# First raw-Bass version of the fused window-recurrence, MLP and top-2 expert block: a five-engine software pipeline with hand-placed semaphores and split float32r matmuls

A Trainium2 kernel in raw Bass, reviewed for correctness before it was run.

## The reference

~~~python
import numpy as np
import jax
import jax.numpy as jnp
def _softmax(x, axis=-1):
    return jax.nn.softmax(x, axis=axis)
def _gelu(x):
    return jax.nn.gelu(x, approximate=True)
def _silu(x):
    return jax.nn.silu(x)
def _sigmoid(x):
    return jax.nn.sigmoid(x)
def _layernorm(x, axis=-1, eps=1e-05):
    m = jnp.mean(x, axis=axis, keepdims=True)
    v = jnp.var(x, axis=axis, keepdims=True)
    return (x - m) / jnp.sqrt(v + eps)
def _scatter_add(tgt, idx, src, axis=0):
    return tgt.at[idx].add(src)
def _segment_sum(src, seg, n):
    return jax.ops.segment_sum(src, seg, n)
kernel_name = 'mk_metaformer_d1_conv_nhwc384_r4_dcdbd2'
def setup_inputs(seed: int=0):
    np.random.seed(seed)
    _w = jnp.asarray
    def _rec_inputs():
        import jax
        import jax.numpy as jnp
        _gk = jax.random.key(seed)
        x = -0.000357 + 1 * jax.random.normal(jax.random.fold_in(_gk, 1), (16, 56, 56, 96), jnp.float32)
        return x
    x = _rec_inputs()
    def _L0_conv_setup():
        import jax, jax.numpy as jnp
        import numpy as np
        WS = 7
        EPS = 1e-05
        def _ln(x, w, b):
            mu = jnp.mean(x, axis=-1, keepdims=True)
            var = jnp.mean((x - mu) ** 2, axis=-1, keepdims=True)
            return (x - mu) / jnp.sqrt(var + EPS) * w + b
        def _mamba(xw, A, Bm, Cm):
            xB = xw @ Bm
            xs = jnp.swapaxes(xB, 0, 1)
            def step(h, xb):
                h = xb + h @ A
                return (h, h)
            h0 = jnp.zeros_like(xs[0])
            _, hs = jax.lax.scan(step, h0, xs)
            h = jnp.swapaxes(hs, 0, 1)
            return h @ Cm
        key = jax.random.key(seed)
        ks = jax.random.split(key, 12)
        dim = 96
        hid = 4 * dim
        s = 1.0 / np.sqrt(dim)
        d = {}
        d['x'] = jax.random.normal(ks[0], (16, 56, 56, dim), jnp.float32)
        d['A'] = jax.random.normal(ks[1], (dim, dim), jnp.float32) * (1.0 / dim)
        d['Bm'] = jax.random.normal(ks[2], (dim, dim), jnp.float32) * s
        d['Cm'] = jax.random.normal(ks[3], (dim, dim), jnp.float32) * s
        d['ln1_w'] = jnp.ones((dim,), jnp.float32)
        d['ln1_b'] = jnp.zeros((dim,), jnp.float32)
        d['ln2_w'] = jnp.ones((dim,), jnp.float32)
        d['ln2_b'] = jnp.zeros((dim,), jnp.float32)
        d['W1'] = jax.random.normal(ks[4], (dim, hid), jnp.float32) * s
        d['b1'] = jnp.zeros((hid,), jnp.float32)
        d['W2'] = jax.random.normal(ks[5], (hid, dim), jnp.float32) * (1.0 / np.sqrt(hid))
        d['b2'] = jnp.zeros((dim,), jnp.float32)
        return d
    _L0_conv_all = _L0_conv_setup()
    _L0_conv_in = {k: v for k, v in _L0_conv_all.items() if k in ('A', 'Bm', 'Cm', 'ln1_w', 'ln1_b', 'ln2_w', 'ln2_b', 'W1', 'b1', 'W2', 'b2')}
    del _L0_conv_all
    def _L0_ffn_setup():
        import jax, jax.numpy as jnp
        import numpy as np
        NUM_EXPERTS = 4
        TOP_K = 2
        DIM = 96
        HID = 4 * DIM
        key = jax.random.key(seed)
        ks = jax.random.split(key, 5)
        B, S = (16, 512)
        scale_in = 1.0 / np.sqrt(DIM)
        scale_hid = 1.0 / np.sqrt(HID)
        return {'x': jax.random.normal(ks[0], (B, S, DIM), dtype=jnp.float32), 'gate_w': jax.random.normal(ks[1], (DIM, NUM_EXPERTS), dtype=jnp.float32) * scale_in, 'gate_b': jnp.zeros((NUM_EXPERTS,), dtype=jnp.float32), 'w1': jax.random.normal(ks[2], (NUM_EXPERTS, DIM, HID), dtype=jnp.float32) * scale_in, 'b1': jnp.zeros((NUM_EXPERTS, HID), dtype=jnp.float32), 'w2': jax.random.normal(ks[3], (NUM_EXPERTS, HID, DIM), dtype=jnp.float32) * scale_hid, 'b2': jnp.zeros((NUM_EXPERTS, DIM), dtype=jnp.float32)}
    _L0_ffn_all = _L0_ffn_setup()
    _L0_ffn_in = {k: v for k, v in _L0_ffn_all.items() if k in ('gate_w', 'gate_b', 'w1', 'b1', 'w2', 'b2')}
    del _L0_ffn_all
    return {'x': x, 'L0_conv_A': _L0_conv_in['A'], 'L0_conv_Bm': _L0_conv_in['Bm'], 'L0_conv_Cm': _L0_conv_in['Cm'], 'L0_conv_ln1_w': _L0_conv_in['ln1_w'], 'L0_conv_ln1_b': _L0_conv_in['ln1_b'], 'L0_conv_ln2_w': _L0_conv_in['ln2_w'], 'L0_conv_ln2_b': _L0_conv_in['ln2_b'], 'L0_conv_W1': _L0_conv_in['W1'], 'L0_conv_b1': _L0_conv_in['b1'], 'L0_conv_W2': _L0_conv_in['W2'], 'L0_conv_b2': _L0_conv_in['b2'], 'L0_ffn_gate_w': _L0_ffn_in['gate_w'], 'L0_ffn_gate_b': _L0_ffn_in['gate_b'], 'L0_ffn_w1': _L0_ffn_in['w1'], 'L0_ffn_b1': _L0_ffn_in['b1'], 'L0_ffn_w2': _L0_ffn_in['w2'], 'L0_ffn_b2': _L0_ffn_in['b2']}
def reference(x, L0_conv_A, L0_conv_Bm, L0_conv_Cm, L0_conv_ln1_w, L0_conv_ln1_b, L0_conv_ln2_w, L0_conv_ln2_b, L0_conv_W1, L0_conv_b1, L0_conv_W2, L0_conv_b2, L0_ffn_gate_w, L0_ffn_gate_b, L0_ffn_w1, L0_ffn_b1, L0_ffn_w2, L0_ffn_b2):
    import jax
    import jax.numpy as jnp
    def _L0_conv_ref(x, A, Bm, Cm, ln1_w, ln1_b, ln2_w, ln2_b, W1, b1, W2, b2):
        import jax, jax.numpy as jnp
        import numpy as np
        WS = 7
        EPS = 1e-05
        def _ln(x, w, b):
            mu = jnp.mean(x, axis=-1, keepdims=True)
            var = jnp.mean((x - mu) ** 2, axis=-1, keepdims=True)
            return (x - mu) / jnp.sqrt(var + EPS) * w + b
        def _mamba(xw, A, Bm, Cm):
            xB = xw @ Bm
            xs = jnp.swapaxes(xB, 0, 1)
            def step(h, xb):
                h = xb + h @ A
                return (h, h)
            h0 = jnp.zeros_like(xs[0])
            _, hs = jax.lax.scan(step, h0, xs)
            h = jnp.swapaxes(hs, 0, 1)
            return h @ Cm
        Bn, H, W, C = x.shape
        ws = WS
        w = x.reshape(Bn, H // ws, ws, W // ws, ws, C)
        w = w.transpose(0, 1, 3, 2, 4, 5).reshape(-1, ws * ws, C)
        w = _ln(w, ln1_w, ln1_b)
        w = _mamba(w, A, Bm, Cm)
        xr = w.reshape(Bn, H // ws, W // ws, ws, ws, C)
        xr = xr.transpose(0, 1, 3, 2, 4, 5).reshape(Bn, H, W, C)
        y = _ln(xr, ln2_w, ln2_b)
        y = jax.nn.gelu(y @ W1 + b1, approximate=False) @ W2 + b2
        return xr + y
    def _L0_ffn_ref(x, gate_w, gate_b, w1, b1, w2, b2):
        import jax, jax.numpy as jnp
        import numpy as np
        NUM_EXPERTS = 4
        TOP_K = 2
        DIM = 96
        HID = 4 * DIM
        scores = jnp.einsum('bsd,de->bse', x, gate_w) + gate_b
        probs = jax.nn.softmax(scores, axis=-1)
        topk_vals, topk_idx = jax.lax.top_k(probs, TOP_K)
        mask = jnp.sum(jax.nn.one_hot(topk_idx, NUM_EXPERTS, dtype=probs.dtype), axis=-2)
        masked = probs * mask
        masked = masked / (jnp.sum(masked, axis=-1, keepdims=True) + 1e-09)
        h = jax.nn.gelu(jnp.einsum('bsd,edh->ebsh', x, w1) + b1[:, None, None, :], approximate=False)
        y = jnp.einsum('ebsh,ehd->ebsd', h, w2) + b2[:, None, None, :]
        out = jnp.einsum('bse,ebsd->bsd', masked, y)
        return out
    def _gn(v, G=32, eps=1e-05):
        B_, H_, W_, C_ = v.shape
        g = v.reshape(B_, H_, W_, G, C_ // G)
        m = jnp.mean(g, axis=(1, 2, 4), keepdims=True)
        s = jnp.var(g, axis=(1, 2, 4), keepdims=True)
        return ((g - m) / jnp.sqrt(s + eps)).reshape(v.shape)
    def _ln_c(v, eps=1e-06):
        m = jnp.mean(v, axis=-1, keepdims=True)
        s = jnp.var(v, axis=-1, keepdims=True)
        return (v - m) / jnp.sqrt(s + eps)
    def _ln_t(v, eps=1e-05):
        m = jnp.mean(v, axis=-1, keepdims=True)
        s = jnp.var(v, axis=-1, keepdims=True)
        return (v - m) / jnp.sqrt(s + eps)
    def _to_tokens(v):
        B_, H_, W_, C_ = v.shape
        return v.reshape(B_, H_ * W_, C_)
    def _from_tokens(t, like):
        return t.reshape(like.shape)
    x = x + _L0_conv_ref(_ln_c(x), L0_conv_A, L0_conv_Bm, L0_conv_Cm, L0_conv_ln1_w, L0_conv_ln1_b, L0_conv_ln2_w, L0_conv_ln2_b, L0_conv_W1, L0_conv_b1, L0_conv_W2, L0_conv_b2)
    t = _to_tokens(x)
    t = t + _L0_ffn_ref(_ln_t(t), L0_ffn_gate_w, L0_ffn_gate_b, L0_ffn_w1, L0_ffn_b1, L0_ffn_w2, L0_ffn_b2)
    x = _from_tokens(t, x)
    return x
_drawn_inputs = setup_inputs
def setup_inputs(seed=0):
    import zlib
    import numpy as np
    out = dict(_drawn_inputs(seed))
    spreads = {'L0_conv_ln1_w': (1.0, 0.2),
     'L0_conv_ln1_b': (0.0, 0.1),
     'L0_conv_ln2_w': (1.0, 0.2),
     'L0_conv_ln2_b': (0.0, 0.1),
     'L0_conv_b1': (0.0, 0.1),
     'L0_conv_b2': (0.0, 0.1),
     'L0_ffn_gate_b': (0.0, 0.1),
     'L0_ffn_b1': (0.0, 0.1),
     'L0_ffn_b2': (0.0, 0.1)}
    factors = {}
    for name, (base, spread) in spreads.items():
        noise = np.random.default_rng([zlib.crc32(name.encode()), seed]).standard_normal(out[name].shape)
        drawn = base * np.exp(spread * noise) if base else spread * noise
        out[name] = jnp.asarray(drawn.astype(out[name].dtype))
    for name, factor in factors.items():
        out[name] = (out[name] * factor).astype(out[name].dtype)
    return out
~~~

## The kernel

A first version; none has passed the check yet.

The kernel treats each of the 49 in-window positions as a tile of 1024 windows by 96 channels and carries the recurrence from tile to tile. In one period it overlaps the first layernorm of tile p+3, the recurrence of p+2, the MLP and gate of p+1 and the experts of p. Every large product is split into float32r high and low parts, so three fast matmuls come close to fp32. All ordering is by monotone semaphores, with edge periods unrolled and the middle 44 in a per-engine `Fori`.

~~~python
from contextlib import ExitStack
import concourse.bass as bass
from concourse import mybir
F32 = mybir.dt.float32
F32R = mybir.dt.float32r
ALU = mybir.AluOpType
ACT = mybir.ActivationFunctionType
AX_X = mybir.AxisListType.X
P = 128
WIN = 7
TILES = WIN * WIN
SUBS = 8
C = 96
TOK = SUBS * P
BANK = 512
HID = 384
KB = HID // P
EXPERTS = 4
SLOTS = KB * (1 + EXPERTS)
KR = C + 2
EPS_C, EPS_1, EPS_T = 1e-6, 1e-5, 1e-5
COL_B, COL_W1, COL_E = 0, C, C + HID
COL_G = COL_E + EXPERTS * HID
WCOLS = COL_G + 2 * EXPERTS
HI_ON_ACT = (0, 2, 4, 6, 8, 10, 12, 14)
HI_ON_DVE = tuple(s for s in range(SLOTS) if s not in HI_ON_ACT)
GATE_STEPS = 14
LN_STEPS = 4
MOMENT_STEPS = 3
class Period:
    def __init__(self, p, par=None):
        self.number = isinstance(p, int)
        self.p = p
        self.par = p % 2 if par is None else par
        has = lambda t: not self.number or 0 <= t < TILES
        self.final = has(p - 1)
        self.experts = has(p)
        self.mlp = has(p + 1)
        self.recur = has(p + 2)
        self.first_ln = has(p + 3)
    def next(self):
        return Period(self.p + 1, 1 - self.par) if not self.number else Period(self.p + 1)
    def has_unit(self, s):
        return self.mlp if s < KB else self.experts
    def unit(self, s):
        if self.number and self.p < 0:
            return s
        if self.number and self.p == TILES - 1:
            return KB + SLOTS * self.p - KB + s
        return SLOTS * self.p + KB + s
    def up_buf(self, s):
        if self.number and self.p == TILES - 1:
            return self.unit(s) % 2
        return (KB + SLOTS * self.par + s) % 2
    def before(self, s, slots):
        mlp, here = sum(x < KB for x in slots), sum(x < s for x in slots)
        if self.number and self.p < 0:
            return here
        if self.number and self.p == TILES - 1:
            return len(slots) * self.p + here
        return len(slots) * self.p + mlp + here
    def group(self, g):
        if self.number and self.p < 0:
            return 0
        if self.number and self.p == TILES - 1:
            return 5 * self.p + g
        return 5 * self.p + 1 + g
    def last_group(self):
        if self.number and self.p == TILES:
            return 5 * (self.p - 1) + EXPERTS
        return 5 * self.p
def periods(eng):
    for p in range(-3, 1):
        yield Period(p)
    with eng.Fori(1, TILES - 5, 2) as p:
        yield Period(p, 1)
        yield Period(p + 1, 0)
    for p in range(TILES - 4, TILES + 1):
        yield Period(p)
def build_program(nc, x, A, Bm, Cm, ln1_w, ln1_b, ln2_w, ln2_b, W1, b1, W2, b2,
                  gate_w, gate_b, ew1, eb1, ew2, eb2, out):
    ctx = ExitStack()
    def sb(name, shape, dt=F32):
        return ctx.enter_context(nc.sbuf_tensor(name, shape, dt))
    def sem(name):
        return ctx.enter_context(nc.semaphore(name))
    with ctx:
        up_ps = ctx.enter_context(nc.psum_tensor("up_ps", [P, 2, TOK], F32))
        y_ps = ctx.enter_context(nc.psum_tensor("y_ps", [P, TOK], F32))
        misc = ctx.enter_context(nc.psum_tensor("misc", [P, TOK], F32))
        misc_tok = misc[:, :].rearrange("p (b n) -> p b n", b=2)[:, :, 0:4 * C]
        w_raw = sb("w_raw", [C, COL_G + EXPERTS])
        w_sc = sb("w_sc", [C, COL_E])
        w_hi = sb("w_hi", [KR, WCOLS], F32R)
        w_lo = sb("w_lo", [C, WCOLS], F32R)
        b_row = sb("b_row", [1, WCOLS])
        b_hi = sb("b_hi", [1, WCOLS], F32R)
        b_lo = sb("b_lo", [1, WCOLS], F32R)
        b1_row = sb("b1_row", [1, HID])
        a_raw = sb("a_raw", [C, 2, C])
        a_hi = sb("a_hi", [C, 2, C], F32R)
        a_lo = sb("a_lo", [C, 2, C], F32R)
        d_raw = sb("d_raw", [P, SLOTS, C])
        d_hi = sb("d_hi", [P, SLOTS, C], F32R)
        d_lo = sb("d_lo", [P, SLOTS, C], F32R)
        b2_col = sb("b2_col", [C, 1 + EXPERTS])
        ln_col = sb("ln_col", [C, 4])
        ident = sb("ident", [P, P])
        neg_half = sb("neg_half", [P, SUBS])
        euler = sb("euler", [P, SUBS * EXPERTS])
        before = sb("before", [P, EXPERTS, EXPERTS])
        x_in = sb("x_in", [P, 2, SUBS, C])
        x_n = sb("x_n", [P, SUBS, C])
        xr = sb("xr", [P, SUBS, C])
        xr_n = sb("xr_n", [P, SUBS, C])
        x_xr = sb("x_xr", [P, SUBS, C])
        acc = sb("acc", [P, 2, SUBS, C])
        acc_n = sb("acc_n", [P, SUBS, C])
        weighted = sb("weighted", [P, SUBS, C])
        out_sb = sb("out_sb", [P, 2, SUBS, C])
        stats = sb("stats", [P, 3, SUBS, 6])
        apart = sb("apart", [P, 3, SUBS])
        mean2 = sb("mean2", [P, 3, SUBS])
        sq_dev = sb("sq_dev", [P, 3, SUBS])
        neg_mean = sb("neg_mean", [P, 3, SUBS])
        var_eps = sb("var_eps", [P, 3, SUBS])
        rstd = sb("rstd", [P, 3, SUBS])
        x_hi = sb("x_hi", [KR, TOK], F32R)
        x_lo = sb("x_lo", [C, TOK], F32R)
        h_hi = sb("h_hi", [C, TOK], F32R)
        h_lo = sb("h_lo", [C, TOK], F32R)
        y_hi = sb("y_hi", [KR, TOK], F32R)
        y_lo = sb("y_lo", [C, TOK], F32R)
        t_hi = sb("t_hi", [KR, 2, TOK], F32R)
        t_lo = sb("t_lo", [C, 2, TOK], F32R)
        g = sb("g", [P, 3, TOK])
        g_hi = sb("g_hi", [P, 3, TOK], F32R)
        g_lo = sb("g_lo", [P, 3, TOK], F32R)
        y_sb = sb("y_sb", [C, TOK])
        score = sb("score", [P, SUBS, EXPERTS])
        top = sb("top", [P, SUBS])
        below = sb("below", [P, SUBS, EXPERTS])
        ex = sb("ex", [P, SUBS, EXPERTS])
        more = sb("more", [P, SUBS, EXPERTS, EXPERTS])
        same = sb("same", [P, SUBS, EXPERTS, EXPERTS])
        rank = sb("rank", [P, SUBS, EXPERTS])
        kept = sb("kept", [P, SUBS, EXPERTS])
        sum_all = sb("sum_all", [P, SUBS])
        sum_kept = sb("sum_kept", [P, SUBS])
        denom = sb("denom", [P, SUBS])
        inv = sb("inv", [P, SUBS])
        weight = sb("weight", [P, 2, SUBS, EXPERTS])
        w_loaded = sem("w_loaded")
        bias_rows = sem("bias_rows")
        x_loaded = [sem("x_loaded0"), sem("x_loaded1")]
        stored = [sem("stored0"), sem("stored1")]
        const_step = sem("const_step")
        prep = sem("prep")
        rows_set = sem("rows_set")
        bias_sums = sem("bias_sums")
        up_done, down_done = sem("up_done"), sem("down_done")
        x_turned, xr_turned, acc_turned = sem("x_turned"), sem("xr_turned"), sem("acc_turned")
        h_summed, xr_summed, scored = sem("h_summed"), sem("xr_summed"), sem("scored")
        y_turned = sem("y_turned")
        gelu_done, act_hi_done, y_copied = sem("gelu_done"), sem("act_hi_done"), sem("y_copied")
        x_hi_ok, h_hi_ok, y_hi_ok, t_hi_ok = sem("x_hi_ok"), sem("h_hi_ok"), sem("y_hi_ok"), sem("t_hi_ok")
        xr_copied = sem("xr_copied")
        dve_hi_done, lo_done = sem("dve_hi_done"), sem("lo_done")
        x_lo_ok, h_lo_ok, y_lo_ok, t_lo_ok = sem("x_lo_ok"), sem("h_lo_ok"), sem("y_lo_ok"), sem("t_lo_ok")
        stats_ok = [sem(f"stats_ok{k}") for k in range(3)]
        moments_ok = [sem(f"moments_ok{k}") for k in range(3)]
        x_xr_ok, x2_ok = sem("x_xr_ok"), sem("x2_ok")
        weighted_ok, summed = sem("weighted_ok"), sem("summed")
        gate_step = sem("gate_step")
        ln_step = [sem(f"ln_step{k}") for k in range(3)]
        normed = [sem(f"normed{k}") for k in range(3)]
        ex_ok = sem("ex_ok")
        W_PARTS = 18
        CONSTS = 8
        block = ctx.enter_context(nc.Block())
        @block.sync
        def _(sp):
            def load(t, par):
                sp.dma_start(x_in[:, par, :, :].rearrange("p s c -> p (s c)"), x[t, :, :]).then_inc(x_loaded[par], 16)
            def store(t, par):
                sp.wait_ge(summed, EXPERTS * t + EXPERTS)
                sp.dma_start(out[t, :, :], out_sb[:, par, :, :].rearrange("p s c -> p (s c)")).then_inc(stored[par], 16)
            def reload(t, par):
                sp.wait_ge(x_xr_ok, t - 1)
                load(t, par)
            load(0, 0)
            load(1, 1)
            for t in (2, 3, 4):
                reload(t, t % 2)
            with sp.Fori(1, TILES - 5, 2) as p:
                store(p - 1, 0)
                reload(p + 4, 1)
                store(p, 1)
                reload(p + 5, 0)
            for t in range(TILES - 5, TILES):
                store(t, t % 2)
            sp.wait_ge(stored[0], 16 * ((TILES + 1) // 2))
            sp.wait_ge(stored[1], 16 * (TILES // 2))
        @block.gpsimd
        def _(pool):
            pool.memset(ident[:, :], 0.0).then_inc(const_step, 1)
            pool.wait_ge(const_step, 1)
            pool.affine_select(out=ident[:, :], in_=ident[:, :], compare_op=ALU.not_equal, fill=1.0,
                               base=0, pattern=[[-1, P]], channel_multiplier=1).then_inc(const_step, 1)
            pool.memset(neg_half[:, :], -0.5).then_inc(const_step, 1)
            pool.memset(euler[:, :], 2.718281828459045).then_inc(const_step, 1)
            pool.memset(before[:, :, :], 0.0).then_inc(const_step, 1)
            pool.wait_ge(const_step, 5)
            for i in range(1, EXPERTS):
                pool.memset(before[:, i, 0:i], 1.0).then_inc(const_step, 1)
            pool.wait_ge(const_step, CONSTS)
            def per_token(ap):
                return ap.unsqueeze(2).to_broadcast([P, SUBS, C])
            def normalise(k, t, src, dst, turned, scale, eps):
                pool.wait_ge(moments_ok[k], t + 1)
                pool.tensor_tensor(neg_mean[:, k, :], mean2[:, k, :], neg_half[:, :], ALU.mult).then_inc(ln_step[k], 1)
                pool.tensor_scalar(var_eps[:, k, :], sq_dev[:, k, :], scale / C, eps, ALU.mult, ALU.add).then_inc(ln_step[k], 1)
                pool.wait_ge(ln_step[k], LN_STEPS * t + 2)
                pool.tensor_tensor(rstd[:, k, :], var_eps[:, k, :], neg_half[:, :], ALU.pow).then_inc(ln_step[k], 1)
                if not (isinstance(t, int) and t == 0):
                    pool.wait_ge(turned, t)
                pool.tensor_tensor(dst[:, :, :], src, per_token(neg_mean[:, k, :]), ALU.add).then_inc(ln_step[k], 1)
                pool.wait_ge(ln_step[k], LN_STEPS * t + 4)
                pool.tensor_tensor(dst[:, :, :], dst[:, :, :], per_token(rstd[:, k, :]), ALU.mult).then_inc(normed[k], 1)
            for q in periods(pool):
                if q.mlp:
                    normalise(2, q.p + 1, acc[:, 1 - q.par, :, :], acc_n, acc_turned, 1.0, EPS_T)
                if q.first_ln:
                    normalise(0, q.p + 3, x_in[:, 1 - q.par, :, :], x_n, x_turned, 1.0 + EPS_1, EPS_C * EPS_1)
                if q.recur:
                    normalise(1, q.p + 2, xr[:, :, :], xr_n, xr_turned, 1.0, EPS_1)
                if q.mlp:
                    t = q.p + 1
                    pool.wait_ge(gate_step, GATE_STEPS * t + 3)
                    pool.tensor_tensor(ex[:, :, :].rearrange("p s e -> p (s e)"), euler[:, :],
                                       below[:, :, :].rearrange("p s e -> p (s e)"), ALU.pow).then_inc(ex_ok, 1)
        @block.scalar
        def _(act):
            act.dma_start(w_raw[:, COL_B:COL_W1], Bm[:, :]).then_inc(w_loaded, 16)
            act.dma_start(w_raw[:, COL_W1:COL_E], W1[:, :]).then_inc(w_loaded, 16)
            act.dma_start(w_raw[:, COL_E:COL_G].rearrange("d (e h) -> d e h", e=EXPERTS),
                          ew1.rearrange("e d h -> d e h")).then_inc(w_loaded, 16)
            act.dma_start(w_raw[:, COL_G:COL_G + EXPERTS], gate_w[:, :]).then_inc(w_loaded, 16)
            act.dma_start(a_raw[:, 0, :], A[:, :]).then_inc(w_loaded, 16)
            act.dma_start(a_raw[:, 1, :], Cm[:, :]).then_inc(w_loaded, 16)
            act.dma_start(d_raw[:, 0:KB, :], W2.rearrange("(k p) c -> p k c", p=P)).then_inc(w_loaded, 16)
            for e in range(EXPERTS):
                act.dma_start(d_raw[:, KB * (1 + e):KB * (2 + e), :],
                              ew2[e, :, :].rearrange("(k p) c -> p k c", p=P)).then_inc(w_loaded, 16)
            act.dma_start(b2_col[:, 0:1], b2[:, :]).then_inc(w_loaded, 16)
            act.dma_start(b2_col[:, 1:1 + EXPERTS], eb2[:, :]).then_inc(w_loaded, 16)
            for i, v in enumerate((ln1_w, ln1_b, ln2_w, ln2_b)):
                act.dma_start(ln_col[:, i:i + 1], v[:, :]).then_inc(w_loaded, 16)
            act.dma_start(b1_row[:, :], b1[:, :]).then_inc(w_loaded, 16)
            act.dma_start(b_row[:, COL_E:COL_G], eb1[:, :]).then_inc(w_loaded, 16)
            act.dma_start(b_row[:, COL_G:COL_G + EXPERTS], gate_b[:, :]).then_inc(w_loaded, 16)
            act.wait_ge(prep, W_PARTS)
            act.dma_start(w_hi[C:C + 1, :].bitcast(F32), b_hi[:, :].bitcast(F32)).then_inc(bias_rows, 16)
            act.dma_start(w_hi[C + 1:KR, :].bitcast(F32), b_lo[:, :].bitcast(F32)).then_inc(bias_rows, 16)
            def gelu(q, s):
                n, r, u = q.unit(s), s % 3, q.up_buf(s)
                act.wait_ge(up_done, n + 1)
                if not (q.number and n < 3):
                    act.wait_ge(lo_done, n - 2)
                act.activation(g[:, r, :], up_ps[:, u, :], ACT.Gelu).then_inc(gelu_done, 1)
                if s in HI_ON_ACT:
                    act.wait_ge(gelu_done, n + 1)
                    if not (q.number and n < 3):
                        act.wait_ge(down_done, n - 2)
                    act.copy(g_hi[:, r, :], g[:, r, :]).then_inc(act_hi_done, 1)
            def hi_part(t, made, dst, done):
                act.wait_ge(made, t + 1)
                act.copy(dst, misc[0:C, :]).then_inc(done, 1)
            for q in periods(act):
                for s in range(SLOTS):
                    nx = q.next()
                    if s + 2 < SLOTS:
                        if q.has_unit(s + 2):
                            gelu(q, s + 2)
                    elif q.recur:
                        gelu(nx, s + 2 - SLOTS)
                    if s % KB == KB - 1 and q.has_unit(s):
                        grp = s // KB
                        n = q.group(grp)
                        act.wait_ge(down_done, q.unit(s) + 1)
                        if not (q.number and n == 0):
                            act.wait_ge(y_turned, n)
                        act.activation(y_sb[:, :], y_ps[0:C, :], ACT.Identity,
                                       bias=b2_col[:, grp:grp + 1]).then_inc(y_copied, 1)
                    if s == 1 and q.recur:
                        hi_part(q.p + 2, x_turned, x_hi[0:C, :], x_hi_ok)
                    if s == 4 and q.recur:
                        hi_part(q.p + 2, h_summed, h_hi[:, :], h_hi_ok)
                    if s == 7 and q.recur:
                        act.wait_ge(xr_summed, q.p + 3)
                        act.copy(xr[:, :, :].rearrange("p (b s) c -> p b (s c)", b=2), misc_tok).then_inc(xr_copied, 1)
                    if s == 8 and q.mlp:
                        hi_part(q.p + 1, acc_turned, t_hi[0:C, 1 - q.par, :], t_hi_ok)
                    if s == 11 and q.recur:
                        hi_part(q.p + 2, xr_turned, y_hi[0:C, :], y_hi_ok)
        @block.vector
        def _(dve):
            def f(ap):
                return ap.bitcast(F32)
            for rows in (x_hi[C:KR, :], y_hi[C:KR, :], t_hi[C:KR, 0, :], t_hi[C:KR, 1, :]):
                dve.memset(f(rows), 1.0).then_inc(rows_set, 1)
            for state in (h_hi, h_lo):
                dve.memset(f(state[:, :]), 0.0).then_inc(rows_set, 1)
            done = [0]
            def part(ins):
                done[0] += 1
                ins.then_inc(prep, 1)
            dve.wait_ge(w_loaded, 16 * 20)
            part(dve.tensor_scalar(w_sc[:, COL_B:COL_W1], w_raw[:, COL_B:COL_W1], ln_col[:, 0:1], None, ALU.mult))
            part(dve.tensor_scalar(w_sc[:, COL_W1:COL_E], w_raw[:, COL_W1:COL_E], ln_col[:, 2:3], None, ALU.mult))
            part(dve.memset(b_row[:, COL_G + EXPERTS:WCOLS], 0.0))
            part(dve.memset(f(w_lo[:, COL_G + EXPERTS:WCOLS]), 0.0))
            part(dve.tensor_copy(w_hi[0:C, COL_E:COL_G + EXPERTS], w_raw[:, COL_E:COL_G + EXPERTS]))
            part(dve.tensor_copy(w_lo[:, COL_G:COL_G + EXPERTS], w_raw[:, COL_G:COL_G + EXPERTS]))
            part(dve.tensor_copy(a_hi[:, :, :], a_raw[:, :, :]))
            part(dve.tensor_copy(d_hi[:, :, :], d_raw[:, :, :]))
            dve.wait_ge(prep, 2)
            part(dve.tensor_copy(w_hi[0:C, 0:COL_E], w_sc[:, :]))
            dve.wait_ge(prep, 9)
            part(dve.tensor_tensor(w_lo[:, 0:COL_E], w_sc[:, :], f(w_hi[0:C, 0:COL_E]), ALU.subtract))
            part(dve.tensor_tensor(w_lo[:, COL_E:COL_G], w_raw[:, COL_E:COL_G], f(w_hi[0:C, COL_E:COL_G]), ALU.subtract))
            part(dve.tensor_tensor(w_hi[0:C, COL_G + EXPERTS:WCOLS], w_raw[:, COL_G:COL_G + EXPERTS],
                                   f(w_hi[0:C, COL_G:COL_G + EXPERTS]), ALU.subtract))
            part(dve.tensor_tensor(a_lo[:, :, :], a_raw[:, :, :], f(a_hi[:, :, :]), ALU.subtract))
            part(dve.tensor_tensor(d_lo[:, :, :], d_raw[:, :, :], f(d_hi[:, :, :]), ALU.subtract))
            dve.wait_ge(bias_sums, 1)
            part(dve.tensor_copy(b_row[:, COL_B:COL_W1], misc[0:1, 0:C]))
            part(dve.tensor_tensor(b_row[:, COL_W1:COL_E], misc[0:1, BANK:BANK + HID], b1_row[:, :], ALU.add))
            dve.wait_ge(prep, 16)
            part(dve.tensor_copy(b_hi[:, :], b_row[:, :]))
            dve.wait_ge(prep, 17)
            part(dve.tensor_tensor(b_lo[:, :], b_row[:, :], f(b_hi[:, :]), ALU.subtract))
            assert done[0] == W_PARTS
            dve.wait_ge(const_step, CONSTS)
            def unit_lo(q, s):
                n, r = q.unit(s), s % 3
                if s in HI_ON_ACT:
                    dve.wait_ge(act_hi_done, q.before(s, HI_ON_ACT) + 1)
                    dve.tensor_tensor(g_lo[:, r, :], g[:, r, :], f(g_hi[:, r, :]), ALU.subtract).then_inc(lo_done, 1)
                else:
                    dve.wait_ge(gelu_done, n + 1)
                    if not (q.number and n < 3):
                        dve.wait_ge(down_done, n - 2)
                    dve.tensor_copy(g_hi[:, r, :], g[:, r, :]).then_inc(dve_hi_done, 1)
                    dve.wait_ge(dve_hi_done, q.before(s, HI_ON_DVE) + 1)
                    dve.tensor_tensor(g_lo[:, r, :], g[:, r, :], f(g_hi[:, r, :]), ALU.subtract).then_inc(lo_done, 1)
            def lo_part(t, hi_ok, hi, lo, lo_ok):
                dve.wait_ge(hi_ok, t + 1)
                dve.tensor_tensor(lo, misc[0:C, :], f(hi), ALU.subtract).then_inc(lo_ok, 1)
            def moments(k, t, src):
                for s in range(SUBS):
                    ins = dve.bn_stats(stats[:, k, s, :], src[:, s, :])
                ins.then_inc(stats_ok[k], 1)
                dve.wait_ge(stats_ok[k], MOMENT_STEPS * t + 1)
                mean_e, dev_e, mean_o, dev_o = (stats[:, k, :, i] for i in (1, 2, 4, 5))
                dve.tensor_tensor(apart[:, k, :], mean_e, mean_o, ALU.subtract).then_inc(stats_ok[k], 1)
                if not (isinstance(t, int) and t == 0):
                    dve.wait_ge(normed[k], t)
                dve.tensor_tensor(mean2[:, k, :], mean_e, mean_o, ALU.add)
                dve.wait_ge(stats_ok[k], MOMENT_STEPS * t + 2)
                dve.scalar_tensor_tensor(apart[:, k, :], in0=apart[:, k, :], scalar=C / 4, in1=apart[:, k, :],
                                         op0=ALU.mult, op1=ALU.mult)
                dve.tensor_tensor(sq_dev[:, k, :], dev_e, dev_o, ALU.add).then_inc(stats_ok[k], 1)
                dve.wait_ge(stats_ok[k], MOMENT_STEPS * t + 3)
                dve.tensor_tensor(sq_dev[:, k, :], sq_dev[:, k, :], apart[:, k, :], ALU.add).then_inc(moments_ok[k], 1)
            def tok4(ap):
                return ap.rearrange("p (b s) c -> p b s c", b=2)
            def combine(t, par, e, turned):
                w = weight[:, par, :, e].rearrange("p (b s) -> p b s", b=2).unsqueeze(3).to_broadcast([P, 2, 4, C])
                if not (isinstance(t, int) and t == 0 and e == 0):
                    dve.wait_ge(summed, EXPERTS * t + e)
                dve.wait_ge(y_turned, turned + 1)
                dve.tensor_tensor(tok4(weighted[:, :, :]), misc_tok.rearrange("p b (s c) -> p b s c", s=4), w,
                                  ALU.mult).then_inc(weighted_ok, 1)
                dve.wait_ge(weighted_ok, EXPERTS * t + e + 1)
                if e < EXPERTS - 1:
                    dst = acc
                else:
                    dst = out_sb
                    if not (isinstance(t, int) and t < 2):
                        dve.wait_ge(stored[par], 8 * (t - par))
                dve.tensor_tensor(dst[:, par, :, :], acc[:, par, :, :], weighted[:, :, :], ALU.add).then_inc(summed, 1)
            def gate(t, par):
                base, k = GATE_STEPS * t, [0]
                def step(ins):
                    k[0] += 1
                    ins.then_inc(gate_step, 1)
                def after(n):
                    dve.wait_ge(gate_step, base + n)
                by_i = score[:, :, :].unsqueeze(3).to_broadcast([P, SUBS, EXPERTS, EXPERTS])
                by_j = score[:, :, :].unsqueeze(2).to_broadcast([P, SUBS, EXPERTS, EXPERTS])
                row = lambda a: a.unsqueeze(2).to_broadcast([P, SUBS, EXPERTS])
                dve.wait_ge(scored, t + 1)
                step(dve.tensor_reduce(score[:, :, :], misc[:, 0:SUBS * 2 * EXPERTS].rearrange(
                    "p (s l e) -> p s e l", s=SUBS, l=2), AX_X, ALU.add))
                after(1)
                step(dve.tensor_reduce(top[:, :], score[:, :, :], AX_X, ALU.max))
                after(2)
                step(dve.tensor_tensor(below[:, :, :], score[:, :, :], row(top[:, :]), ALU.subtract))
                step(dve.tensor_tensor(more[:, :, :, :], by_j, by_i, ALU.is_gt))
                step(dve.tensor_tensor(same[:, :, :, :], by_j, by_i, ALU.is_equal))
                after(5)
                first = before[:, :, :].unsqueeze(1).to_broadcast([P, SUBS, EXPERTS, EXPERTS])
                step(dve.tensor_tensor(same[:, :, :, :], same[:, :, :, :], first, ALU.mult))
                after(6)
                step(dve.tensor_tensor(more[:, :, :, :], more[:, :, :, :], same[:, :, :, :], ALU.add))
                after(7)
                step(dve.tensor_reduce(rank[:, :, :], more[:, :, :, :], AX_X, ALU.add))
                dve.wait_ge(ex_ok, t + 1)
                step(dve.tensor_reduce(sum_all[:, :], ex[:, :, :], AX_X, ALU.add))
                after(8)
                step(dve.scalar_tensor_tensor(kept[:, :, :], in0=rank[:, :, :], scalar=2.0, in1=ex[:, :, :],
                                              op0=ALU.is_lt, op1=ALU.mult))
                after(10)
                step(dve.tensor_reduce(sum_kept[:, :], kept[:, :, :], AX_X, ALU.add))
                after(11)
                step(dve.scalar_tensor_tensor(denom[:, :], in0=sum_all[:, :], scalar=1e-9, in1=sum_kept[:, :],
                                              op0=ALU.mult, op1=ALU.add))
                after(12)
                step(dve.reciprocal(inv[:, :], denom[:, :]))
                after(13)
                step(dve.tensor_tensor(weight[:, par, :, :], kept[:, :, :], row(inv[:, :]), ALU.mult))
                assert k[0] == GATE_STEPS
            for q in periods(dve):
                te, tm, tp, tl = q.p, q.p + 1, q.p + 2, q.p + 3
                par, npar = q.par, 1 - q.par
                for s in range(SLOTS):
                    nx = q.next()
                    if s + 2 < SLOTS:
                        if q.has_unit(s + 2):
                            unit_lo(q, s + 2)
                    elif q.recur:
                        unit_lo(nx, s + 2 - SLOTS)
                    if s == 0 and q.final:
                        combine(te - 1, npar, EXPERTS - 1, q.last_group())
                    if s == 1 and q.recur:
                        lo_part(tp, x_hi_ok, x_hi[0:C, :], x_lo[:, :], x_lo_ok)
                    if s == 3 and q.mlp:
                        dve.wait_ge(y_turned, q.group(0) + 1)
                        dve.tensor_tensor(acc[:, npar, :, :].rearrange("p (b s) c -> p b (s c)", b=2), misc_tok,
                                          x_xr[:, :, :].rearrange("p (b s) c -> p b (s c)", b=2), ALU.add).then_inc(x2_ok, 1)
                        dve.wait_ge(x2_ok, tm + 1)
                        moments(2, tm, acc[:, npar, :, :])
                    if s == 4 and q.recur:
                        lo_part(tp, h_hi_ok, h_hi[:, :], h_lo[:, :], h_lo_ok)
                    if s == 5 and q.first_ln:
                        dve.wait_ge(x_loaded[npar], 8 * (tl - npar) + 16)
                        moments(0, tl, x_in[:, npar, :, :])
                    if s in (6, 9, 12) and q.experts:
                        combine(te, par, s // KB - 2, q.group(s // KB - 1))
                    if s == 7 and q.recur:
                        dve.wait_ge(xr_copied, tp + 1)
                        dve.tensor_tensor(x_xr[:, :, :], xr[:, :, :], x_in[:, par, :, :], ALU.add).then_inc(x_xr_ok, 1)
                        moments(1, tp, xr[:, :, :])
                    if s == 8 and q.mlp:
                        lo_part(tm, t_hi_ok, t_hi[0:C, npar, :], t_lo[:, npar, :], t_lo_ok)
                    if s == 10 and q.mlp:
                        gate(tm, npar)
                    if s == 11 and q.recur:
                        lo_part(tp, y_hi_ok, y_hi[0:C, :], y_lo[:, :], y_lo_ok)
        @block.tensor
        def _(pe):
            pe.wait_ge(w_loaded, 16 * 20)
            pe.matmul(misc[0:1, 0:C], ln_col[:, 1:2], w_raw[:, COL_B:COL_W1], start=True, stop=True)
            pe.matmul(misc[0:1, BANK:BANK + HID], ln_col[:, 3:4], w_raw[:, COL_W1:COL_E],
                      start=True, stop=True).then_inc(bias_sums, 1)
            pe.wait_ge(const_step, CONSTS)
            pe.wait_ge(prep, W_PARTS)
            pe.wait_ge(bias_rows, 32)
            pe.wait_ge(rows_set, 6)
            HALVES = (slice(0, BANK), slice(BANK, TOK))
            def product(dst, rows, terms):
                for i, (w, v) in enumerate(terms):
                    for h in HALVES:
                        ins = pe.matmul(dst[0:rows, h], w, v[:, h], start=(i == 0), stop=(i == len(terms) - 1))
                return ins
            def up(q, s):
                n = q.unit(s)
                if s < KB:
                    hi, lo, col = y_hi[:, :], y_lo[:, :], COL_W1 + P * s
                    if s == 0:
                        pe.wait_ge(y_lo_ok, q.p + 2)
                else:
                    hi, lo, col = t_hi[:, q.par, :], t_lo[:, q.par, :], COL_E + P * (s - KB)
                    if s == KB:
                        pe.wait_ge(t_lo_ok, q.p + 1)
                if not (q.number and n < 2):
                    pe.wait_ge(gelu_done, n - 1)
                c = slice(col, col + P)
                product(up_ps[:, q.up_buf(s), :], P, ((w_hi[:, c], hi), (w_hi[0:C, c], lo),
                                                      (w_lo[:, c], hi[0:C, :]))).then_inc(up_done, 1)
            def down(q, s):
                n, r, grp, k = q.unit(s), s % 3, s // KB, s % KB
                pe.wait_ge(lo_done, n + 1)
                if k == 0 and not (q.number and q.group(grp) == 0):
                    pe.wait_ge(y_copied, q.group(grp))
                terms = ((d_hi[:, s, :], g_hi[:, r, :]), (d_hi[:, s, :], g_lo[:, r, :]), (d_lo[:, s, :], g_hi[:, r, :]))
                for i, (w, v) in enumerate(terms):
                    for h in HALVES:
                        ins = pe.matmul(y_ps[0:C, h], w, v[:, h], start=(k == 0 and i == 0), stop=(k == KB - 1 and i == 2))
                ins.then_inc(down_done, 1)
            freed = [None]
            def use_misc(q, release, value):
                if freed[0] is not None:
                    pe.wait_ge(*freed[0])
                freed[0] = (release, value)
            def to_channels(src):
                for s in range(SUBS):
                    ins = pe.transpose(misc[0:C, s * P:(s + 1) * P], src[:, s, :], ident[:, :])
                return ins
            def turn_y(n):
                pe.wait_ge(y_copied, n + 1)
                for s in range(SUBS):
                    ins = pe.transpose(misc_tok[:, s // 4, (s % 4) * C:(s % 4 + 1) * C],
                                       y_sb[:, s * P:(s + 1) * P], ident[0:C, 0:C])
                ins.then_inc(y_turned, 1)
            for q in periods(pe):
                te, tm, tp = q.p, q.p + 1, q.p + 2
                par, npar = q.par, 1 - q.par
                if not q.number:
                    freed[0] = (weighted_ok, EXPERTS * (te - 1) + 3)
                if q.number and te == TILES - 4:
                    freed[0] = (weighted_ok, EXPERTS * (te - 1) + 3)
                for s in range(SLOTS):
                    nx = q.next()
                    if s + 2 < SLOTS:
                        if q.has_unit(s + 2):
                            up(q, s + 2)
                    elif q.recur:
                        up(nx, s + 2 - SLOTS)
                    if q.has_unit(s):
                        down(q, s)
                    if s == 0 and q.final:
                        use_misc(q, weighted_ok, EXPERTS * te)
                        turn_y(q.last_group())
                    if s == 1 and q.recur:
                        use_misc(q, x_lo_ok, tp + 1)
                        pe.wait_ge(normed[0], tp + 1)
                        to_channels(x_n).then_inc(x_turned, 1)
                    if s == 3 and q.mlp:
                        use_misc(q, x2_ok, tm + 1)
                        turn_y(q.group(0))
                    if s == 4 and q.recur:
                        use_misc(q, h_lo_ok, tp + 1)
                        pe.wait_ge(x_lo_ok, tp + 1)
                        if not (q.number and tp == 0):
                            pe.wait_ge(h_lo_ok, tp)
                        c = slice(COL_B, COL_W1)
                        product(misc, C, ((w_hi[:, c], x_hi[:, :]), (w_hi[0:C, c], x_lo[:, :]), (w_lo[:, c], x_hi[0:C, :]),
                                          (a_hi[:, 0, :], h_hi[:, :]), (a_hi[:, 0, :], h_lo[:, :]),
                                          (a_lo[:, 0, :], h_hi[:, :]))).then_inc(h_summed, 1)
                    if s in (6, 9, 12) and q.experts:
                        e = s // KB - 2
                        use_misc(q, weighted_ok, EXPERTS * te + e + 1)
                        turn_y(q.group(e + 1))
                    if s == 7 and q.recur:
                        use_misc(q, xr_copied, tp + 1)
                        pe.wait_ge(h_lo_ok, tp + 1)
                        for b in range(SUBS):
                            v = slice(b * P, (b + 1) * P)
                            dst = misc_tok[:, b // 4, (b % 4) * C:(b % 4 + 1) * C]
                            pe.matmul(dst, h_hi[:, v], a_hi[:, 1, :], start=True, stop=False)
                            pe.matmul(dst, h_lo[:, v], a_hi[:, 1, :], start=False, stop=False)
                            ins = pe.matmul(dst, h_hi[:, v], a_lo[:, 1, :], start=False, stop=True)
                        ins.then_inc(xr_summed, 1)
                    if s == 8 and q.mlp:
                        use_misc(q, t_lo_ok, tm + 1)
                        pe.wait_ge(normed[2], tm + 1)
                        to_channels(acc_n).then_inc(acc_turned, 1)
                    if s == 10 and q.mlp:
                        use_misc(q, gate_step, GATE_STEPS * tm + 1)
                        pe.wait_ge(t_lo_ok, tm + 1)
                        c = slice(COL_G, WCOLS)
                        for b in range(SUBS):
                            v = slice(b * P, (b + 1) * P)
                            dst = misc[:, 2 * EXPERTS * b:2 * EXPERTS * (b + 1)]
                            pe.matmul(dst, t_hi[:, npar, v], w_hi[:, c], start=True, stop=False)
                            ins = pe.matmul(dst, t_lo[:, npar, v], w_lo[:, c], start=False, stop=True)
                        ins.then_inc(scored, 1)
                    if s == 11 and q.recur:
                        use_misc(q, y_lo_ok, tp + 1)
                        pe.wait_ge(normed[1], tp + 1)
                        to_channels(xr_n).then_inc(xr_turned, 1)
NAMES = ("x", "L0_conv_A", "L0_conv_Bm", "L0_conv_Cm", "L0_conv_ln1_w", "L0_conv_ln1_b", "L0_conv_ln2_w",
         "L0_conv_ln2_b", "L0_conv_W1", "L0_conv_b1", "L0_conv_W2", "L0_conv_b2", "L0_ffn_gate_w",
         "L0_ffn_gate_b", "L0_ffn_w1", "L0_ffn_b1", "L0_ffn_w2", "L0_ffn_b2")
def kernel(**inputs):
    import numpy as np
    import concourse.bacc as bacc
    from concourse.bass_utils import run_bass_kernel_spmd
    B, H, W, ch = inputs["x"].shape
    a = {n: np.asarray(inputs[n]) for n in NAMES}
    win = a["x"].reshape(B, H // WIN, WIN, W // WIN, WIN, ch).transpose(2, 4, 0, 1, 3, 5)
    a["x"] = win.reshape(TILES, P, SUBS * C)
    for n in ("L0_conv_ln1_w", "L0_conv_ln1_b", "L0_conv_ln2_w", "L0_conv_ln2_b", "L0_conv_b2"):
        a[n] = a[n].reshape(C, 1)
    for n in ("L0_conv_b1", "L0_ffn_gate_b", "L0_ffn_b1"):
        a[n] = a[n].reshape(1, -1)
    a["L0_ffn_b2"] = a["L0_ffn_b2"].T
    nc = bacc.Bacc("TRN2", target_bir_lowering=False, num_devices=1)
    arrays, args = {}, []
    for n in NAMES:
        v = np.ascontiguousarray(a[n])
        arrays[f"in_{n}"] = v
        args.append(nc.dram_tensor(f"in_{n}", v.shape, mybir.dt.from_np(v.dtype), kind="ExternalInput").ap())
    out = nc.dram_tensor("out_0", (TILES, P, SUBS * C), F32, kind="ExternalOutput").ap()
    build_program(nc, *args, out)
    r = run_bass_kernel_spmd(nc, [arrays], core_ids=[0])
    got = np.asarray(r.results[0]["out_0"]).reshape(WIN, WIN, B, H // WIN, W // WIN, ch)
    return np.ascontiguousarray(got.transpose(2, 3, 0, 4, 1, 5)).reshape(B, H, W, ch)
~~~

## The check

The check is the build for the chip, then a run in the instruction-level simulator with its race detector on. The run must end, and the outputs must be finite and agree with the reference within bounds. The ways it can end:

A. it passes
B. a data race: two accesses to the same memory (SBUF, PSUM or DRAM) that nothing orders, a PSUM bank conflict among them
C. a semaphore race: a wait that different increments can meet, or an increment or clear that is not ordered with a wait and can change what the wait sees
D. deadlock or hang: instructions wait on each other for ever, whether the build finds the cycle, the simulator stops, or the run times out
E. NaN or inf turns up in an output or on the way
F. wrong values: finite, but they differ from the reference by more than the check allows
G. a read of memory that was never written or still holds another tile's data, or an access out of bounds
H. the build refuses the kernel: no space, an operand or instruction that the hardware rules do not allow, or a check of the builder such as low-precision accumulation
I. the chip stops the program with an error

## The review, before the run

**PSUM.** `up_ps` takes 4 banks, `y_ps` 2 and `misc` 2, so all 8 are used.
- `up_ps`: `up` waits `gelu_done >= n-1` before reusing the buffer of unit n-2.
- `y_ps`: `down` at `k == 0` waits `y_copied >= group`, so ACT has drained the previous group.
- `misc` is the crowded one. Each `use_misc` waits for the last reader of the previous use. The `*_lo_ok` releases come from DVE after it waited on ACT's `*_hi_ok`, so ACT and DVE never read `misc` together.
- On loop entry `freed` becomes `EXPERTS * (te - 1) + 3`, which is the previous period's slot-12 combine. It is reset again at 45.
- The Trainium skill's PSUM page says a first matmul clears written-bits over its whole bank. The xr and gate groups sharing a bank run one after another, so no open sum is lost.

**Counts.**
- The loop covers p = 1..44; periods -3..0 and 45..49 are unrolled.
- Units: p=-1 gives 0..2, p=0 gives 3..17, p=47 gives 708..722 and p=48 gives 723..734. There is no gap.
- Groups: p=47 ends at 240, p=48 covers 241..244, and `last_group` at 49 is 244.
- `before` at p=48 is `len*48 + here`; the absent MLP slots cancel the lead of p=-1.
- `prep` has 18 increments, `const_step` 8, `gate_step` 14 per tile and `w_loaded` 20 DMAs. Each matches its wait.
- Stores are 25 even and 24 odd, as SP's final waits expect.

**Reuse in flight.**
- `x_in`: `reload` waits `x_xr_ok >= t-1`. That follows Pool's read through `normed[0]`, the transposes and `xr_copied`.
- `g`, `g_hi`, `g_lo` have three slots and 15 is a multiple of 3. The waits `lo_done >= n-2` and `down_done >= n-2` cover both the ACT and DVE producers.
- `xr` is overwritten only after PE passed `normed[1]` for the previous tile.
- `t_hi`, `y_hi`, `h_hi`: PE's last reads precede the PE instruction whose semaphore ACT waits on.
- `acc` and `weight` alternate by parity; combine e=3 in slot 0 precedes the rewrites in slots 3 and 10.
- `out_sb` waits `stored[par] >= 8*(t-par)`.
- Same-engine read-after-write has waits throughout. The uncounted `mean2`, squared `apart` and first seven `bn_stats` rely on a later counted DVE instruction.

**Deadlock.** PE slot s needs ACT and DVE unit work from slot s-2. For that unit work, ACT slot s needs `up(s+2)` and `down(s-1)`; DVE slot s needs the same or earlier. Pool's order 2, 0, 1, `ex` matches DVE slots 3, 5, 7, 10. PE slot 11 needs only gate step 1, so the `ex_ok` wait closes no cycle. SP's alternating store and reload follow DVE periods.

**Uninitialised data.** Rows 96–97 of the `_hi` activations are set to 1. Those rows of `w_hi` arrive by DMA and `bias_rows >= 32` guards them. All columns of `w_hi`, `w_lo` and `b_row` are written. SBUF totals about 194 KB per partition, and the Trainium skill's SBUF page gives about 208 KiB usable.

**Numerics.** The folded double layernorm, `v(1+e1) + ec*e1`, is algebraically right. The `C/4` term merges the even and odd moments. Rank with the `before` mask reproduces top-k ties, and the 1e-9 in `denom` is scaled by `sum_all` correctly. Scores keep near-fp32 accuracy; a near-tie flip stays possible but unlikely.

**Least trust.** The build's treatment of float32r operands written through F32 views: `dve.memset(f(rows), 1.0)` and the two DMAs bitcast to F32. The bitcast is needed on these queues, because the Trainium skill's DMA page says a float32r destination always casts and casting is GpSimd-only. The values are already representable, so only a rule about producer types could object. Next are `ALU.pow` on GpSimd and register pressure from the many symbolic waits. None of these is contradicted by code or page.

A 54, B 9, C 2, D 5, E 2, F 8, G 2, H 17, I 1.

Forecast: A.

## The result

The version passed the check.

## Why

The check passed, so the build accepted every instruction and the run raised no race, hang or value error. No earlier try and no run with a part left out is shown. The slips named below are therefore argued from the code and were not run.

**The shared `misc` banks.** Up to eleven uses a period share one tile. `use_misc` makes PE wait for the last reader of the previous use. In the loop the builder's memory of that use is reset by `freed[0] = (weighted_ok, EXPERTS * (te - 1) + 3)`. The last use of period p-1 is slot 12, `combine` with e = 2, which brings `weighted_ok` to 4(p-1)+3, so the number is exact. The same line stands for period 45. Without the resets, the first `misc` wait of the loop body would keep the constant left by period 0, already met in later iterations. The order would then rest on `down` of slot 0, which PE issues first: it waits for `lo_done` of a unit that DVE handles in slot 13, after that combine.

**Unit numbers over edges.** Units run 0–2 at p = -1, 3–17 at p = 0, up to 722 at p = 47, then 723–734 at p = 48. At p = 48 the slots 0–2 are absent, and `unit` gives 720 + s, so s = 3 yields 723. `up_buf` has its own branch there: the general formula gives (3+s) % 2, which for s = 3 is 0, the buffer of unit 722. The branch gives 723 % 2 = 1. Without it the wait in `up`, `gelu_done >= n - 1`, would cover only units up to 721. The order would then rest on PE's `down` of unit 722, issued before that `up`, which waits `lo_done >= 723` and so follows unit 722's gelu.

**Sub-counts.** `before` for the ACT slots reaches 8·47 + 2 + 8 = 386 after p = 47. At p = 48, slot 4 gives 384 + 2 = 386, the next index. Groups end at 240 for p = 47 and run 241–244 after it; `last_group` at 49 returns 244.

**Three-slot g buffers.** Fifteen slots are a multiple of three, so `s % 3` equals the unit modulo 3. ACT overwrites `g` after `lo_done >= n - 2`, which means the reads of unit n-3's `g` are finished. Either producer overwrites `g_hi` after `down_done >= n - 2`. `g_lo` on the ACT slots is covered through `act_hi_done`.

**DMA buffers.** `reload` of tile t waits `x_xr_ok >= t - 1`, the sum that reads tile t-2 from the same buffer. That sum follows Pool's read through `normed[0]`, the transpose and `xr_copied`. Each parity has its own semaphore, and the next transfer on it is held until the previous one has been waited for.

**Progress.** PE's `down(s)` needs DVE's `unit_lo`, placed at the head of DVE slot s-2. DVE's gate in slot 10 waits for Pool's `ex_ok`. Pool needs `gate_step` at 14t+3 and, ahead of that, DVE moments from slots 3, 5 and 7. The moments need PE no later than slot 7. The gate steps need `scored` from PE slot 10, whose own waits reach no DVE work past slot 9, so these waits close no cycle.

**Values.** With 48 even and 48 odd channels, merging adds 48·48/96 = 24 = `C / 4` times the squared difference of means. The two stacked layernorms fold into `1.0 + EPS_1` and `EPS_C * EPS_1`. The biases of the `Bm`, `W1`, expert up and gate products enter as two rows against ones rows, and the output biases enter on ACT through `b2_col`. The gate has hi·hi, hi·lo and lo·hi terms.

**Not settled.** The margin of the numeric agreement is not shown, nor how near any top-2 decision came to flipping. The pass shows that the build took the float32r bitcasts and `ALU.pow` on Pool, but not how much room its checks left.

## On a chip

A simulator pass leaves open how the float32r splits, Pool's `pow` and the Gelu table behave on silicon, and whether a top-2 near-tie flips there. The Trainium skill's page on ScalarE activation LUTs says the tables are fitted to error budgets and not fp32-exact; nothing shown gives a chip run of this kernel or of `pow`.

## The review in hindsight

The forecast was right. The deciding step was counting the edge periods with numbers: "p=47 gives 708..722 and p=48 gives 723..734. There is no gap", together with the `freed` value at loop entry and the cancelled lead in `before`. Those are places where a hand-counted pipeline of this shape can slip.

The place it trusted least, float32r bytes written through F32 views, was accepted by the build, and it had rightly reasoned that the DMA bitcast avoids a cast on a queue that cannot cast.

One real gap is that the parity of `up_ps` was closed only by the wait on `gelu_done`. That wait is enough by itself only if unit n-1 does not share the buffer of unit n, and the separate branch of `up_buf` for p = 48 was not checked. At that seam PE's `down` of unit 722 also stands before the write of unit 723. The deadlock paragraph was also short: it asserted the slot distances without following Pool's chain in detail. Both conclusions hold.

## What to carry to other kernels

In a pipeline ordered by monotone counters, compute the index at each seam: first short period, loop entry, loop exit and last short period. Check the buffer number separately from the wait value, because a wait up to unit n-2 does not cover a buffer whose last user was unit n-1. Where a builder keeps Python state across a symbolic loop, check that the state is reset to the loop-relative value at entry and after exit. For DMA, keep one semaphore per in-flight buffer, as the Trainium skill's DMA page advises.
